# A change to a kernel

A Trainium2 kernel in raw Bass. Each change is traced through the code before it is run; then its result is given, and at the end why.

## The inputs

From the reference program:

~~~python
kernel_name = 'mk_flamingo_gated_d4_seqx_r8_3ce2c0'
~~~

The reference program's inputs, by name, type and shape:

~~~text
x: float32 [16, 128, 256]
fside_S2_0: float32 [128]
ctx_2048: float32 [16, 128, 256]
mask_BxS2_ik0: int32 [16, 128]
mask_BxSxS2_ff0: float32 [16, 128, 128]
g_xattn: float32 [4]
g_ffn: float32 [4]
L0_xattn_k: float32 [16, 256]
L0_ffn_gate_w: float32 [256, 32]
L0_ffn_w_gate: float32 [32, 256, 96]
L0_ffn_w_up: float32 [32, 256, 96]
L0_ffn_w_down: float32 [32, 96, 256]
L1_xattn_Wq: float32 [256, 256]
L1_xattn_bq: float32 [256]
L1_xattn_Wk: float32 [256, 256]
L1_xattn_bk: float32 [256]
L1_xattn_Wv: float32 [256, 256]
L1_xattn_bv: float32 [256]
L1_xattn_Wo: float32 [256, 256]
L1_xattn_bo: float32 [256]
L1_xattn_ln_gamma: float32 [256]
L1_xattn_ln_beta: float32 [256]
L1_xattn_residual_scale: float32 []
L1_ffn_W_gate: float32 [16, 256]
L1_ffn_W_qkv: float32 [768, 256]
L2_xattn_wq: float32 [256, 2048]
L2_xattn_wk: float32 [256, 512]
L2_xattn_wv: float32 [256, 512]
L2_xattn_wo: float32 [2048, 256]
L2_xattn_wk_ctx: float32 [256, 512]
L2_xattn_wv_ctx: float32 [256, 512]
L2_xattn_q_norm_w: float32 [128]
L2_xattn_k_norm_w: float32 [128]
L2_ffn_gate_w: float32 [1024, 256]
L2_ffn_gate_b: float32 [1024]
L2_ffn_val_w: float32 [1024, 256]
L2_ffn_val_b: float32 [1024]
L2_ffn_out_w: float32 [256, 1024]
L2_ffn_out_b: float32 [256]
L3_xattn_wq: float32 [256, 256]
L3_xattn_bq: float32 [256]
L3_xattn_wk: float32 [256, 256]
L3_xattn_bk: float32 [256]
L3_xattn_wv: float32 [256, 256]
L3_xattn_bv: float32 [256]
L3_xattn_wo: float32 [256, 256]
L3_xattn_bo: float32 [256]
L3_ffn_w12: float32 [8, 256, 256]
L3_ffn_w3: float32 [8, 256, 128]
L3_ffn_router_w: float32 [8, 256]
L3_ffn_expert_bias: float32 [8]
L3_ffn_sw1: float32 [1024, 256]
L3_ffn_sw2: float32 [1024, 256]
L3_ffn_sw3: float32 [256, 1024]
~~~

## The kernel

This version passes the check below. Parts that the changes do not touch are left out, as marked.

~~~python
from contextlib import ExitStack
import concourse.bass as bass
import numpy as np
from concourse import mybir
ALU = mybir.AluOpType
ACT = mybir.ActivationFunctionType
AX = mybir.AxisListType
F32 = mybir.dt.float32
BF16 = mybir.dt.bfloat16
I32 = mybir.dt.int32
U16 = mybir.dt.uint16
B, P, C = 16, 128, 256
# ... lines 13 to 519 left out
def phase_gating0(nc, D, G):
    NE, TOPK, SB = L0["NE"], L0["TOPK"], L0["SB"]
    CAP = 2 * (B * P * TOPK // NE)
    FLOOR = -3.0e38
    with Phase(nc, "gate0") as ph:
# ... lines 525 to 539 left out
        def turned(b):
            if b < SB:
                return xT[b % 4][:]
            return G["xnT"][:, :, (b - SB) * P:(b - SB + 1) * P]
# ... lines 544 to 553 left out
        def _(pe):
            def turn(b):
                pe.wait_ge(nm.xn_ready, b + 1)
                if b >= 2:
                    pe.wait_ge(xT_ready, b - 1)
                for k in range(KC):
                    last = pe.transpose(pT[b % 2][:, k * P:(k + 1) * P], nm.xn[b][:, k * P:(k + 1) * P], G["ident"][:])
                last.then_inc(xT_ps, 1)
            def scores(b):
                pe.wait_ge(xT_ready, b + 1)
                if b >= 2:
                    pe.wait_ge(steps, 2 * (b - 1))
                for k in range(KC):
                    last = pe.matmul(logit(b), lhsT=turned(b)[:, k, :], rhs=G["l0_gate_w"][:, k, :],
                                     start=(k == 0), stop=(k == KC - 1))
                last.then_inc(logits, 1)
            pe.wait_ge(*G["loaded"]["gate"])
            turn(0)
            for b in range(1, B):
                turn(b)
                scores(b - 1)
            scores(B - 1)
            pe.wait_ge(const_in, 48)
            pe.wait_ge(masks, 1)
            picked = chosen[:].rearrange("p b e -> p (b e)")
            pe.matmul(pR[:], lhsT=lower[:], rhs=picked, start=True, stop=True)
            for d in range(1, B):
                pe.matmul(pR[:, d * NE:], lhsT=onesb[:], rhs=picked[:, 0:(B - d) * NE], start=False, stop=True,
                          skip_group_check=True)
            for b in range(SB):
                last = pe.matmul(pC[:, 0:NE], lhsT=onesb[:], rhs=chosen[:, b, :], start=(b == 0), stop=(b == SB - 1))
            last.then_inc(ranks, 1)
        @block.scalar
        def _(act):
            for b in range(B):
                act.wait_ge(xT_ps, b + 1)
                if 4 <= b < SB:
                    act.wait_ge(logits, b - 3)
                act.activation(turned(b), pT[b % 2][:, 0:C].rearrange("p (k t) -> p k t", k=KC),
                               ACT.Copy).then_inc(xT_ready, 1)
            act.wait_ge(steps, 2 * B + 2)
            act.activation(probs[:], probs[:], ACT.Exp).then_inc(exp_done, 1)
        @block.vector
        def _(dve):
            ch = Chain(dve, steps, 2 * B + 13)
            ch.turn(0)
            def best(b):
                dve.wait_ge(logits, b + 1)
                ch(dve.max(top[:, b, :], logit(b)))
                ch(dve.match_replace(replaced[:, b, :], top[:, b, :], logit(b), FLOOR))
            nm.statistics(dve, 0)
            nm.statistics(dve, 1)
            for b in range(B):
                if b % nm.GROUP == 1 and b // nm.GROUP + 2 < B // nm.GROUP:
                    nm.statistics(dve, b // nm.GROUP + 2)
                if b >= SB + len(nm.ring):
                    dve.wait_ge(xT_ps, b - len(nm.ring) + 1)
                nm.normalise(dve, b)
                if b >= 3:
                    best(b - 3)
            for b in range(B - 3, B):
                best(b)
            dve.tensor_scalar(chosen[:], replaced[:], FLOOR, None, ALU.is_equal).then_inc(masks, 1)
            for t in range(2):
                L = pL[t][:, 0:B // 2 * NE].rearrange("p (b e) -> p b e", e=NE)
                ch(dve.tensor_tensor(probs[:, t::2, :], L, top[:, t::2, 0:1].to_broadcast([P, B // 2, NE]),
                                     ALU.subtract))
            dve.wait_ge(masks, 1)
            dve.wait_ge(ranks, 1)
            ch(dve.tensor_scalar(need[:], pC[:, 0:NE], 1.0 / P, 63.5 / P, ALU.mult, ALU.add))
            ch(dve.tensor_scalar(need[:], need[:], ROUND, -ROUND, ALU.add, ALU.add))
            ch(dve.tensor_tensor(prod[:], need[:].unsqueeze(1).to_broadcast([P, NE, NE]),
                                 below[:].rearrange("p (e f) -> p e f", e=NE), ALU.mult))
            ch(dve.tensor_reduce(offs[:], prod[:], AX.X, ALU.add))
            R = pR[:].rearrange("p (b e) -> p b e", e=NE)
            ch(dve.scalar_tensor_tensor(slot[:], R[:, 0:SB, :], 1.0, offs[:].unsqueeze(1).to_broadcast([P, SB, NE]),
                                        ALU.add, ALU.add))
            ch(dve.tensor_tensor(slot[:], slot[:], chosen[:, 0:SB, :], ALU.mult))
            ch(dve.scalar_tensor_tensor(until[:], need[:], float(P), offs[:], ALU.mult, ALU.add))
            dve.wait_ge(exp_done, 1)
            ch(dve.tensor_tensor(probs[:], probs[:], chosen[:], ALU.mult))
            ch(dve.tensor_reduce(red[:], probs[:], AX.X, ALU.add))
# ... lines 636 to 642 stand in the diff
    CH, NC, KT, EC = 384, 8, 3, 4
    XR, YR, GR = 6, 3, 2
    early, late = range(SB, SB + L0["EARLY"]), range(SB + L0["EARLY"], B)
    items = ([("dense", b, c) for b in early for c in range(NC)] + [("routed", j, 0) for j in range(NT)]
             + [("dense", b, c) for b in late for c in range(NC)])
    Q, R0 = len(items), len(early) * NC
    R1 = R0 + NT
    turns = []
    for q in range(Q + 1):
        if R0 <= q + 2 < R1:
            turns.append(("routed", q + 2 - R0))
        if 0 < q:
            turns.append(("hidden", q - 1))
    at = {t: i for i, t in enumerate(turns)}
    outs = {}
    for kind, i, c in items:
        outs.setdefault((kind, i), len(outs))
    lastq = {(kind, i): q for q, (kind, i, c) in enumerate(items)}
    dense_q = [q for q, item in enumerate(items) if item[0] == "dense"]
    lane_at = {dense_q[3 * n + 2]: n for n in range(B)}
    combine_at = {R1 + 4 + 5 * b // 2: b for b in range(SB)}
    assert len(combine_at) == SB and max(combine_at) <= Q + 4
    weight_at = {2 + 2 * b: b for b in range(SB)}
    W = G["W"]
    with Phase(nc, "moe") as ph:
        pG, pU, pT, pO = ([ph.ps(f"{n}{i}") for i in range(2)] for n in ("pG", "pU", "pT", "pO"))
        act_g, hid, hidw = ([ph.sb(f"{n}{i}", [P, CH]) for i in range(2)] for n in ("act_g", "hid", "hidw"))
        hT = [ph.sb(f"hT{i}", [P, KT, P]) for i in range(2)]
        xg = [ph.sb(f"xg{i}", [P, C]) for i in range(XR)]
        xgT = [ph.sb(f"xgT{i}", [P, KC, P]) for i in range(2)]
        y = [ph.sb(f"y{i}", [P, C]) for i in range(YR)]
        yk_all = ph.sb("yk", [P, GR, TOPK * C])
        yk = [yk_all[:, i, :].rearrange("p (k c) -> p k c", k=TOPK) for i in range(GR)]
        slots, slot_i = ph.sb("slots", [P, SB, TOPK]), ph.sb("slot_i", [P, SB, TOPK], I32)
        weight, match = ph.sb("weight", [P, SB, TOPK]), ph.sb("match", [P, TOPK, NE])
        starts = ph.sb("starts", [1, NT])
        passed = yk_all[0:1, :, :].rearrange("p g c -> p (g c)")[:, 0:NT * NE].rearrange("p (j e) -> p j e", e=NE)
        owner, owner_i = ph.sb("owner", [1, NT]), ph.sb("owner_i", [1, NT], I32)
        dx, dy, slot, w_all, xnT = G["route_x"], G["route_y"], G["slot"], G["w_all"], G["xnT"]
        (const_in, steps, slotted, owners, turned, turn_read, gu_ps, silu_done, gated, ready, down_done, out_read,
         scattered, combined) = (
            ph.sem(n) for n in ("const_in", "steps", "slotted", "owners", "turned", "turn_read", "gu_ps", "silu_done",
                                "gated", "ready", "down_done", "out_read", "scattered", "combined"))
        xg_in, y_out = [ph.sem(f"xg_in{i}") for i in range(XR)], [ph.sem(f"y_out{i}") for i in range(YR)]
        yk_in = [ph.sem(f"yk_in{i}") for i in range(GR)]
        lanes = LaneSums(ph, D, G)
        block = ph.block()
        @block.sync
        def _(sp):
            def load(j):
                sp.dma_start(xg[j % XR][:], dx[j * P:(j + 1) * P, :]).then_inc(xg_in[j % XR], 16)
            sp.dma_start(starts[:], D["c_starts0"].unsqueeze(0)).then_inc(const_in, 16)
            lanes_early = len(early) * NC // 3
            lanes.load(sp, 0)
            lanes.load(sp, 1)
            for n in range(2, lanes_early + 1):
                lanes.load(sp, n)
            sp.wait_ge(scattered, 16 * TOPK * SB)
            for j in range(XR):
                load(j)
            for j in range(4):
                sp.wait_ge(turned, at["routed", j] + 1)
                load(j + XR)
            for j in range(NT):
                if j + 4 + XR < NT:
                    sp.wait_ge(turned, at["routed", j + 4] + 1)
                    load(j + 4 + XR)
                sp.wait_ge(out_read, outs["routed", j] + 1)
                sp.dma_start(dy[j * P:(j + 1) * P, :], y[j % YR][:]).then_inc(y_out[j % YR], 16)
            for n in range(lanes_early + 1, lanes_early + 3):
                lanes.load(sp, n)
            sp.wait_ge(down_done, R1)
            sp.wait_ge(combined, 1)
            G["load"](sp, "small")
            for n in range(lanes_early + 3, B):
                lanes.load(sp, n)
        @block.gpsimd
        def _(pool):
            pool.wait_ge(*G["zeroed"])
# ... lines 722 to 728 stand in the diff
                pool.wait_ge(y_out[r], 16 * len(range(r, NT, YR)))
            for b in range(SB):
                if b >= GR:
                    pool.wait_ge(combined, b - GR + 1)
                for k in range(TOPK):
                    pool.indirect_dma_start(yk[b % GR][:, k, :], None, dy,
                                            bass.IndirectOffsetOnAxis(slot_i[:, b, k:k + 1], 0)
                                            ).then_inc(yk_in[b % GR], 16)
        @block.tensor
        def _(pe):
            pe.wait_ge(*G["loaded"]["moe"])
            expert = {}
            def place(t):
                if t >= 2:
                    pe.wait_ge(turn_read, t - 1)
                return pT[t % 2]
            def turn_routed(j):
                bank = place(at["routed", j])
                pe.wait_ge(xg_in[j % XR], 16 * (j // XR + 1))
                for k in range(KC):
                    last = pe.transpose(bank[:, k * P:(k + 1) * P], xg[j % XR][:, k * P:(k + 1) * P], G["ident"][:])
                last.then_inc(turned, 1)
            def turn_hidden(q):
                bank = place(at["hidden", q])
                pe.wait_ge(ready, q + 1)
                if items[q][0] == "routed":
                    last = pe.transpose(bank[0:HID, 0:P], hidw[q % 2][:, 0:HID], G["ident"][:])
                else:
                    for k in range(KT):
                        last = pe.transpose(bank[:, k * P:(k + 1) * P], hidw[q % 2][:, k * P:(k + 1) * P],
                                            G["ident"][:])
                last.then_inc(turned, 1)
            def up(q):
                kind, i, c = items[q]
                if q >= 2:
                    pe.wait_ge(ready, q - 1)
                if kind == "dense":
                    for j, ps in enumerate((pG, pU)):
                        for k in range(KC):
                            w = W["e_gu"][:, k, :].rearrange("p (e t i) -> p e t i", t=2, i=HID)
                            last = pe.matmul(ps[q % 2][:, 0:CH].rearrange("p (e i) -> p e i", i=HID),
                                             lhsT=xnT[:, k, (i - SB) * P:(i - SB + 1) * P],
                                             rhs=w[:, c * EC:(c + 1) * EC, j, :], start=(k == 0), stop=(k == KC - 1))
                else:
                    if i == 0:
                        pe.wait_ge(owners, 1)
                        expert[0] = pe.value_load(owner_i[0:1, 0:1], min_val=0, max_val=NE - 1)
                    pe.wait_ge(turn_read, at["routed", i] + 1)
                    for k in range(KC):
                        last = pe.matmul(pG[q % 2][:, 0:2 * HID], lhsT=xgT[i % 2][:, k, :],
                                         rhs=W["e_gu"][:, k, bass.ds(expert[i] * 2 * HID, 2 * HID)], start=(k == 0),
                                         stop=(k == KC - 1))
                last.then_inc(gu_ps, 1)
                if kind == "routed" and i + 1 < NT:
                    expert[i + 1] = pe.value_load(owner_i[0:1, i + 1:i + 2], min_val=0, max_val=NE - 1)
            def down(q):
                kind, i, c = items[q]
                o = outs[kind, i]
                pe.wait_ge(turn_read, at["hidden", q] + 1)
                if c == 0 and o >= 2:
                    pe.wait_ge(out_read, o - 1)
                if kind == "dense":
                    for k in range(KT):
                        last = pe.matmul(pO[o % 2][:, 0:C], lhsT=hT[q % 2][:, k, :], rhs=W["e_down"][:, c * KT + k, :],
                                         start=(c == 0 and k == 0), stop=(c == NC - 1 and k == KT - 1))
                else:
                    w = W["e_downx"].rearrange("p k c -> p (k c)")[:, bass.ds(expert[i] * C, C)]
                    last = pe.matmul(pO[o % 2][:, 0:C], lhsT=hT[q % 2][0:HID, 0, :], rhs=w, start=True, stop=True)
                last.then_inc(down_done, 1)
            for q in range(Q + 2):
                if q < Q:
                    up(q)
                if R0 <= q + 2 < R1:
                    turn_routed(q + 2 - R0)
                if 0 < q <= Q:
                    turn_hidden(q - 1)
                if q >= 2:
                    down(q - 2)
        @block.scalar
        def _(act):
            def evict_routed(j):
                t = at["routed", j]
                act.wait_ge(turned, t + 1)
                if j >= 2:
                    act.wait_ge(gu_ps, R0 + j - 1)
                act.activation(xgT[j % 2][:].rearrange("p k t -> p (k t)"), pT[t % 2][:, 0:C],
                               ACT.Copy).then_inc(turn_read, 1)
            def evict_hidden(q):
# ... lines 817 to 820 left out
                if items[q][0] == "routed":
                    act.activation(hT[q % 2][0:HID, 0, :], pT[t % 2][0:HID, 0:P], ACT.Copy).then_inc(turn_read, 1)
# ... lines 823 to 825 left out
            def silu(q):
                n = HID if items[q][0] == "routed" else CH
                act.wait_ge(gu_ps, q + 1)
# ... lines 829 to 839 left out
        def _(dve):
            ch = Chain(dve, steps, 256)
            ch.turn(0)
            def weigh(b):
                at_slot = slot[:, b, :].unsqueeze(1).to_broadcast([P, TOPK, NE])
                ch(dve.tensor_tensor(match[:], at_slot, bc(slots[:, b, :], NE), ALU.is_equal))
                ch(dve.tensor_tensor(match[:], match[:], w_all[:, b, :].unsqueeze(1).to_broadcast([P, TOPK, NE]),
# ... lines 847 to 854 left out
            def multiply(q):
# ... lines 856 to 859 left out
                if kind == "routed":
                    dve.tensor_tensor(hidw[q % 2][:, 0:HID], act_g[q % 2][:, 0:HID], pG[q % 2][:, HID:2 * HID],
                                      ALU.mult).then_inc(ready, 1)
                else:
# ... lines 864 to 866 left out
                    dve.tensor_tensor(hidw[q % 2][:].rearrange("p (e i) -> p e i", i=HID),
                                      hid[q % 2][:].rearrange("p (e i) -> p e i", i=HID),
                                      bc(w_all[:, i, c * EC:(c + 1) * EC], HID), ALU.mult).then_inc(ready, 1)
# ... lines 870 to 882 left out
            def combine(b):
                x = G["x_all"][:, b, :]
                dve.wait_ge(yk_in[b % GR], 16 * TOPK * (b // GR + 1))
                for k in range(TOPK):
# ... lines 887 to 889 left out
            for b in range(SB):
# ... lines 891 to 1588 left out
def phase_l2(nc, D, G):
# ... lines 1590 to 1592 left out
    HID = 1024
    HT = HID // P
    with Phase(nc, "l2x") as ph:
# ... lines 1596 to 1629 left out
        f_gate_b, f_val_b, f_out_b, f_gate, f_val = (take(n) for n in (HID, HID, C, HID, HID))
        f_hqT = take(HID // 2).bitcast(BF16).rearrange("p (k t) -> p k t", k=HT)
        f_qx_y = take(C)
        f_th = ph.sb("f_th", [P, HID])
        f_qx_q, f_qh_q = ph.sb("f_qx_q", [P, C], BF16), ph.sb("f_qh_q", [P, HID], BF16)
# ... lines 1635 to 2226 left out
def phase_l3_ffn(nc, D, G, out):
    NE, TOPK, CH, NC = 8, 2, 256, 4
    NT = (B * P * TOPK + NE * (P - 1)) // P
    EARLY, PACE0 = 10, 10
    FLOOR, XR, YR, GR = -3.0e38, 8, 3, 4
    items = ([("shared", b, c) for b in range(EARLY) for c in range(NC)] + [("routed", j, 0) for j in range(NT)]
             + [("shared", b, c) for b in range(EARLY, B) for c in range(NC)])
    Q, R0 = len(items), EARLY * NC
# ... lines 2235 to 2249 left out
    with Phase(nc, "l3f") as ph:
# ... lines 2251 to 2258 left out
        sel, selb = ph.sb("sel", [P, TOPK, B * NE]), ph.sb("selb", [P, B * NE], BF16)
        red, slot = ph.sb("red", [P, B]), ph.sb("slot", [P, B * NE])
        need, offs, until = (ph.sb(n, [P, NE]) for n in ("need", "offs", "until"))
        prod = ph.sb("prod", [P, TOPK, B * NE])
        slots, slot_i = ph.sb("slots", [P, TOPK, B]), ph.sb("slot_i", [P, TOPK, B], I32)
        weight, total = ph.sb("weight", [P, TOPK, B]), ph.sb("total", [P, B])
# ... lines 2265 to 2270 left out
        yk = [ph.sb(f"yk{i}", [P, TOPK, C]) for i in range(GR)]
        dx, dy = G["route_x"], G["route_y"]
        W = G["W"]
        (const_in, logits, exp_done, steps, chosen, ranked, owners, slotted, turned, turn_read, gu_ps,
         silu_done, hid_done, down_done, out_read, scattered, combined, stored) = (
            ph.sem(n) for n in ("const_in", "logits", "exp_done", "steps", "chosen", "ranked", "owners",
                                "slotted", "turned", "turn_read", "gu_ps", "silu_done", "hid_done", "down_done",
# ... lines 2278 to 2287 left out
        def _(sp):
# ... lines 2289 to 2296 left out
            sp.wait_ge(scattered, 16 * TOPK * B)
# ... lines 2298 to 2310 left out
        def _(pool):
# ... lines 2312 to 2314 left out
            for b in range(B):
                for k in range(TOPK):
                    pool.wait_ge(gu_ps, PACE0 + 2 * (TOPK * b + k) // 3)
# ... lines 2318 to 2321 left out
            for b in range(B):
                if b >= GR:
                    pool.wait_ge(combined, b - GR + 1)
                pool.wait_ge(gu_ps, min(R1 + 1 + 3 * b // 2, Q))
                for k in range(TOPK):
# ... lines 2327 to 2330 left out
        def _(pe):
# ... lines 2332 to 2356 left out
            def up(q):
# ... lines 2358 to 2373 left out
                last.then_inc(gu_ps, 1)
# ... lines 2375 to 2425 left out
        def _(act):
# ... lines 2427 to 2431 left out
            def evict_routed(j):
                t = at["routed", j]
                act.wait_ge(turned, t + 1)
                if j >= 2:
                    act.wait_ge(gu_ps, R0 + j - 1)
# ... lines 2437 to 2445 left out
            def silu(q):
                _, n = sources(q)
                act.wait_ge(gu_ps, q + 1)
# ... lines 2449 to 2467 left out
        def _(dve):
# ... lines 2469 to 2491 left out
            def route_slots():
# ... lines 2493 to 2502 left out
                ch(dve.tensor_tensor(prod[:], sel[:], slot[:].unsqueeze(1).to_broadcast([P, TOPK, n]), ALU.mult))
# ... lines 2504 to 2512 left out
            def route_weights():
                n = B * NE
                ch(dve.tensor_tensor(prod[:], sel[:], score[:].rearrange("p b e -> p (b e)").unsqueeze(1)
                                     .to_broadcast([P, TOPK, n]), ALU.mult))
# ... lines 2517 to 2520 left out
                ch(dve.scalar_tensor_tensor(weight[:], weight[:], G["tg"][:, 7:8],
                                            total[:].unsqueeze(1).to_broadcast([P, TOPK, B]), ALU.mult, ALU.mult))
# ... lines 2523 to 2544 left out
            def combine(b):
# ... lines 2546 to 2548 left out
                dve.wait_ge(yk_in[b % GR], 16 * TOPK * (b // GR + 1))
# ... lines 2550 to 2582 left out
def program(nc, D, out):
    with ExitStack() as top:
# ... lines 2585 to 2604 left out
        W["e_downx"] = small[0:L0["HID"], 64:64 + 32 * C].rearrange("p (k n) -> p k n", k=32)
        rows = P * L0["NT"]
# ... lines 2607 to 2627 left out
        def load(sp, what):
# ... lines 2629 to 2634 left out
            if what == "zero":
                sp.dma_start(G["route_x"].rearrange("(j p) c -> p j c", p=P),
                             D["c_zero"].unsqueeze(1).to_broadcast([P, L0["NT"], C])).then_inc(sems["zero"], 16)
# ... lines 2638 to 2647 left out
        with Phase(nc, "moe_data") as md:
            SB, NE = L0["SB"], L0["NE"]
            G["xn_kept"] = [md.sb(f"xn{b}", [P, C]) for b in range(SB)]
            G["xnT"], G["w_all"] = md.sb("xnT", [P, KC, (B - SB) * P]), md.sb("w_all", [P, B, NE])
            G["slot"] = md.sb("slot", [P, SB, NE])
# ... lines 2653 to 2677 left out
def constants():
# ... lines 2679 to 2683 left out
    return {
# ... lines 2685 to 2701 left out
        "c_starts0": (P * np.arange(L0["NT"])).astype(np.float32),
# ... lines 2703 to 2759 left out
~~~

## The check

Each version is built for the chip and then run in the instruction-level simulator with its race detector on. The run must end, and the outputs must be finite and agree with the reference within bounds. A version can fail by a data race, a semaphore race, a deadlock, NaN or inf, wrong values, a read of memory that it has not written, or a refusal by the build. The simulator fills memory that was never written with NaN and refuses most reads of bytes that still belong to an earlier tile. The race detector takes semaphore waits and drains, with what follows from them, as order. Queue order serves between TensorE's matmuls and transposes, except in the row-tile case below; on another engine it does not order a compute instruction's write after an earlier compute instruction's read, whatever the distance. It also counts as data races, when nothing orders them, two engines on one PSUM bank and 32-partition quadrant, reads included; two matmuls from different row tiles of one tiling mode into one bank and quadrant; and two Pool instructions in which different Q7 cores both read or both write the same 16 partitions, the cores being counted from each operand's start partition. A wait on an engine's compute instruction covers its earlier compute instructions. Most reads of SBUF or PSUM bytes last written under another tensor's name are refused, padding included.

## Change 1, to the kernel above

~~~diff
--- before.py
+++ after.py
@@ -636,7 +636,7 @@
             ch(dve.reciprocal(rec[:], red[:]))
             ch(dve.tensor_tensor(probs[:], probs[:], bc(rec[:], NE), ALU.mult))
             dve.scalar_tensor_tensor(G["w_all"][:], R, float(CAP), probs[:], ALU.is_lt, ALU.mult)
-L0 = {"NE": 32, "TOPK": 8, "SB": 9, "EARLY": 4, "HID": 96}
+L0 = {"NE": 32, "TOPK": 8, "SB": 10, "EARLY": 3, "HID": 96}
 L0["NT"] = (L0["SB"] * P * L0["TOPK"] + L0["NE"] * (P - 1)) // P
 def phase_l0_ffn(nc, D, G):
     NE, TOPK, SB, NT, HID = L0["NE"], L0["TOPK"], L0["SB"], L0["NT"], L0["HID"]
@@ -722,7 +722,7 @@
             pool.wait_ge(slotted, 1)
             for b in range(SB):
                 for k in range(TOPK):
-                    pool.wait_ge(gu_ps, 1 + 5 * (TOPK * b + k) // 12)
+                    pool.wait_ge(gu_ps, 1 + 3 * (TOPK * b + k) // 10)
                     pool.indirect_dma_start(dx, bass.IndirectOffsetOnAxis(slot_i[:, b, k:k + 1], 0), G["xn_kept"][b][:],
                                             None).then_inc(scattered, 16)
             for r in range(YR):
~~~

### Trace

1. Hunk 1, the `L0` line: `SB` 9 to 10, `EARLY` 4 to 3. Through `NT`, `items`, `R0`, `lane_at`, `combine_at`, `weight_at`, it touches the sizes of `xn_kept`, `xnT`, `slot`, `slots`, `starts`, `owner` and the DRAM rows. Hunk 2, the Pool scatter loop: the threshold on semaphore `gu_ps` becomes `1 + 3 * (TOPK * b + k) // 10`.

2. Derived counts. `NT` = (10·128·8 + 32·127)//128 = 14304//128 = 111; it was 13280//128 = 103. `early` is range(10, 13), `late` range(13, 16), so every block 10..15 is dense once and 0..9 is routed. `R0` = 3·8 = 24 (was 32), `R1` = 24 + 111 = 135 (unchanged), `Q` = 135 + 24 = 159 (unchanged).

3. Do the tables still index legally? Dense items number 48, and `dense_q[3 * n + 2]` peaks at index 47, the last one. `combine_at` offsets are 0, 2, 5, 7, 10, 12, 15, 17, 20, 22: ten distinct keys, the largest 135 + 4 + 22 = 161, and the assert allows `Q + 4` = 163. Both hold.

4. Shapes. `passed` takes `NT * NE` = 111·32 = 3552 elements of `GR * TOPK * C` = 4096, so it fits. `xn_kept` gains 1 KiB per partition, `xnT` loses 2·128·4 = 1 KiB, and `slot` gains 128 bytes. Growth is small and the total cannot be formed. The dense index `(i - SB) * P` runs 0 to 5 blocks, matching `(B - SB)` = 6.

5. Gate phase. `turned(b)` now uses `xT[b % 4]` for b = 9 too. For b = 9, ScalarE waits `logits` at 6 (`b - 3`), meaning scores 0..5 are done; the earlier occupant of `xT[1]` is b = 5, whose scores are covered. The overwrite is ordered.

6. Scatter pacing, index i = 8b + k from 0 to 79. First trips: i = 0..3 wait for 1 + 0 = 1; i = 4 waits for 1 + 12//10 = 2. Middle: i = 40 waits for 1 + 12 = 13. Last: i = 76 gives 1 + 228//10 = 23; i = 77, 78, 79 give 1 + 23 = 24.

7. Who raises `gu_ps`? `last.then_inc(gu_ps, 1)` stands at the end of `up(q)`, one increment per item, dense or routed. Value 24 needs `up(23)` to complete. Question: can the tensor queue reach `up(23)` while those three scatters are pending?

8. The tensor loop runs `up(q)`, then `if R0 <= q + 2 < R1: turn_routed(q + 2 - R0)`. With `R0` = 24 the first routed turn falls at q = 22. By then `up(0)` to `up(22)` have been issued, so `gu_ps` can be at most 23.

9. `turn_routed(0)` holds `pe.wait_ge(xg_in[j % XR], 16 * (j // XR + 1))`, that is `xg_in[0]` at 16. The only increment comes from `load(0)` on the sync queue, behind `sp.wait_ge(scattered, 16 * TOPK * SB)` = 1280.

10. `scattered` gains 16 per scatter, so 1280 needs all 80. Pool stops at i = 77 on `gu_ps` >= 24, with 77 scatters giving at most 1232. Sync then waits for 1280, the tensor queue waits for `xg_in[0]`, and `up(23)` sits behind that wait in the same instruction stream. The Trainium skill says TensorE pulls only weight loads ahead while matmuls stay in program order, so `up(23)` does not jump the wait. The cycle is closed.

11. The same count under the old values: the last threshold was 1 + 5·71//12 = 30, and the first routed turn fell at q = 30, after `up(30)` made 31 reachable. There the margin was one; here it is minus one. Correct precedence is confirmed: `3 * x // 10` multiplies first.

12. Remaining places: `weight_at` now peaks at 20, and `lanes_early` becomes 24//3 = 8. The bodies of `LaneSums` and `Chain` are left out, so nothing further rests on them.

13. Weighing: sizes, tables and gate ordering close. The cycle Pool → `gu_ps` → tensor → `xg_in` → sync → `scattered` → Pool holds on every schedule, as it depends only on counts and program order. The forecast is a hang in the expert phase before the first routed tile is turned.

Verdict before the run: it deadlocks (chance of passing: 3 in 100).

### Result

The version deadlocked.

~~~text
DeadlockException: Deadlock detected!
simulate(): machine quiescent with 10 timeline(s) still parked — deadlock:
  Core 0: PE waits for SP, SP waits for PL, PL waits for PE.
  The program has branches, so an instruction said to be still to come may never run.
  Core 0: PE is stuck at I-2935 (Matmult, kernel.py:749): moe_xg_in0 (Sem126) is 0 and must be >= 16. SP I-1582 (DMACopy, kernel.py:693) would add 16, but SP is stuck at it; 18 more instructions would add to it.
  Core 0: SP is stuck at I-1582 (DMACopy, kernel.py:693): moe_scattered (Sem124) is 1232 and must be >= 1280. PL I-2373 (DMACopy, kernel.py:726) would add 16, but comes 1 instruction after I-2372, where PL is stuck; 2 more instructions would add to it.
  Core 0: PL is stuck at I-2372 (RegisterMove, just before kernel.py:726): moe_gu_ps (Sem118) is 23 and must be >= 24. PE I-2950 (Matmult, kernel.py:769) would add 1, but comes 12 instructions after I-2935, where PE is stuck; 135 more instructions would add to it.
  Core 0: DVE is stuck at I-9809 (EventSemaphore, just before kernel.py:865): moe_silu_done (Sem119) is 23 and must be >= 24. ACT I-8441 (Activation, kernel.py:831) would add 1, but comes 4 instructions after I-8435, where ACT is stuck; 135 more instructions would add to it.
  Core 0: ACT is stuck at I-8435 (Activation, kernel.py:814): moe_turned (Sem1
~~~

## Trying a fix

Step 10 found this: SP's `moe_scattered` at 1232 of 1280 is its 77 scatters, PL's `moe_gu_ps` at 23 of 24 is its blocked threshold, and PE's `moe_xg_in0` at 0 closes the cycle. The repair must cap the threshold at `R0 - 1` = 23.

~~~diff
--- before.py
+++ after.py
@@ -723,5 +723,5 @@
             for b in range(SB):
                 for k in range(TOPK):
-                    pool.wait_ge(gu_ps, 1 + 3 * (TOPK * b + k) // 10)
+                    pool.wait_ge(gu_ps, min(1 + 3 * (TOPK * b + k) // 10, R0 - 1))
                     pool.indirect_dma_start(dx, bass.IndirectOffsetOnAxis(slot_i[:, b, k:k + 1], 0), G["xn_kept"][b][:],
                                             None).then_inc(scattered, 16)
~~~

The cap changes only the last three waits, from 24 to 23, a count the run already reached before `turn_routed(0)`. All 80 scatters can then issue, `scattered` reaches 1280 and `load(0)` follows. No space or access is added. The risk is a second fault behind the deadlock: the left-out bodies of `LaneSums` and `Chain`, with its 256, meet ten routed blocks for the first time. The printed tables and counts close, so a pass is likely. Chance of passing: 87 in 100.

The patched version passed the check.

The run confirms that the cap clears the deadlock with ten routed blocks kept; the patched version was not run on a chip. It cures the fault and gives up the scaled pace for the last three scatters. "must cap the threshold" is too strong: any thresholds up to 23 would break this cycle. "for the first time" is false: the first run already used ten routed blocks until it stopped. The layer-3 scatter pacing is untouched, and the version that keeps it passed the check; its thresholds end at 30, below its `R0` of 40.

## Why change 1 failed

The rule comes from the code: on three in-order instruction streams with semaphore waits, a pacing threshold in front of the work that the counting queue's blocking wait needs may not exceed the increments issued before that wait. Before the change, a last threshold of 30 stayed within the 31 that could be reached. A chip would hang too (not run); the Trainium skill's page on hangs lists an unsatisfiable set of semaphore waits as a usual cause.

The trace in hindsight. The forecast was right, and steps 6 to 10 decided it. One phrase in step 9 is false: `load(0)` gives the first increment of `xg_in[0]`, not the only one. The message counts 18 more, from `load(6)`, `load(12)` and so on, all later on the same sync queue, so the argument stands. Step 12 set aside `LaneSums` and the `Chain` body as left out, and the verdict did not use them. Step 4 formed no space total; the run reaching this deadlock, and the patched version passing with the same `L0` sizes, settle that doubt.

To carry over. When a change moves the point at which one queue first waits for another's work, or rescales a pacing wait on the first queue's counter, compare the largest threshold in front of the work that the blocking wait needs with the number of increments issued before that wait.
